# A change to a kernel

A Trainium2 kernel in raw Bass. Each change is traced through the code before it is run; then its result is given, and at the end why.

## The inputs

The reference program's inputs, by name, type and shape:

~~~text
L0_attn_x: float32 [16, 256, 256]
L0_attn_nu_log: float32 [32]
L0_attn_theta_log: float32 [32]
L0_attn_B_re: float32 [32, 256]
L0_attn_B_im: float32 [32, 256]
L0_attn_C_re: float32 [256, 32]
L0_attn_C_im: float32 [256, 32]
L0_attn_D: float32 [256]
L0_ffn_proj1: float32 [1024, 256]
L0_ffn_proj1_bias: float32 [1024]
L0_ffn_proj2: float32 [256, 1024]
L0_ffn_proj2_bias: float32 [256]
L0_ffn_gate_w: float32 [256, 8]
L1_attn_Wq: float32 [256, 3072]
L1_attn_Wkv_a: float32 [256, 128]
L1_attn_kv_norm_w: float32 [64]
L1_attn_Wkv_b: float32 [64, 4096]
L1_attn_Wo: float32 [2048, 256]
L1_ffn_base_w: float32 [256, 256]
L1_ffn_base_b: float32 [256]
L1_ffn_router_w: float32 [8, 256]
L1_ffn_router_b: float32 [8]
L1_ffn_lora_A: float32 [8, 256, 16]
L1_ffn_lora_B: float32 [8, 16, 256]
~~~

## The kernel

This version passes the check below. Parts that the changes do not touch are left out, as marked.

~~~python
import math
from contextlib import ExitStack
import numpy as np
import concourse.bass as bass
from concourse import mybir
F32 = mybir.dt.float32
F32R = mybir.dt.float32r
I32 = mybir.dt.int32
ALU = mybir.AluOpType
ACT = mybir.ActivationFunctionType
AX = mybir.AxisListType
NB = 16
T = 256
D = 256
NH = 16
NT = NB * T // 128
NC = NB // 2
LN_EPS = 1e-5
RMS_EPS = 1.1920928955078125e-07
SCALE = 1.0 / float(np.sqrt(192))
BIG = 1e30
OFF_D, OFF_B2, OFF_BB, OFF_RB, OFF_KW, OFF_END = 0, 256, 512, 768, 776, 840
MAGIC = 12582912.0
LN2_HI, LN2_LO = 0.693145751953125, 1.42860682030941723212e-6
INV_LN2 = 1.4426950408889634
ORDER = (("W", 0, 0), ("M", 0, 1), ("M", 0, 0), ("W", 0, 1), ("M", 1, 0),
         ("T", None, 0), ("T", None, 1), ("M", 1, 1), ("W", 1, 1), ("W", 1, 0))
UNITS = 10
HALF_DONE = [1 + max(i for i, (_, of, _) in enumerate(ORDER) if of in (None, h)) for h in range(2)]
LAST_ORDER = (("M", 0, 1), ("M", 0, 0), ("M", 1, 0), ("T", None, 0), ("T", None, 1), ("M", 1, 1),
              ("W", 0, 0), ("W", 1, 1), ("W", 1, 0), ("W", 0, 1))
FIRST_DONE = 1 + max(i for i, (kind, _, _) in enumerate(LAST_ORDER) if kind != "W")
EARLY = 224
TOTAL = NB * UNITS
LAG_T, LAG_V, LAG_L = 4, 6, 6
LAG_O, LAG_R, LAG_C = (7, 8), (9, 10), (10, 11)
EVAC = ((0, 0), (0, 1), (1, 0), (1, 1))
Q_AT = {2: (1, 2), 3: (3, 0), 6: (5,), 7: (7,), 9: (6, 4)}
LAST_Q_AT = {2: (1, 2), 3: (3, 0), 6: (5, 7), 7: (6,), 9: (4,)}
Q0_AT = {}
LAST_LORA, LAST_SUM, LAST_SPREAD = 152, 153, 149
FIRST_LORA, FIRST_SUM = 5, 6
KV_AT, GATE_AT, SCALE_AT, NORM_AT, YN_AT = 1, 2, 6, 0, 4
TURN_AT, TM_AT, TK_AT, LORA_AT, MISC_AT = 6, 6, 8, 8, (8, 9)
GATE_REST, FIRST_REST = 9, 22
PRODUCT_AT = 5
TURN_FIRST = (5, 13, 20, 28, 36, 44, 52)
BU_AT = (7, 14, 20, 28, 36, 44, 52, 60)
SCAN_AT = (10, 14, 20, 28, 36, 44, 52, 60)
Y_AHEAD = {8 * c + 6: c for c in range(2, NC)}
Y_BEHIND = {12: (0, 0), 13: (0, 1), 16: (1, 0), 17: (1, 1), **{8 * c + 7: (c, 1) for c in range(2, NC)}}
L0_STEPS = 70
RING = 6
SEMAPHORES = (
    *[f"x{c}" for c in range(NC)], "x0b", "ident", "const", "nuth", *[f"wu{i}" for i in range(4)], "b1",
    "wd0", "wd1", "bt", "ct", "vec", "wqr",
    "wn0", "wn1", "wm", "wo0", "wo1", "tr", "out0", "out1", "c0", "c1",
    *[f"d{i}" for i in range(3)],
    "tx", "f1", "f2", "bu", "y", "wn_t", "wo_t", "ty", "mi_t", "tk", "tm", "q", "lo", "s", "pv", "o",
    "w1h", "w2h", "bh", "xth", "gelu", "hsh", "th0", "wrh", "wnh", "wmh", "lbh", "woh",
    "yth", "tab", "mi", "kt", "qn", "gx", "mt", "th1", "p", "oth",
    "zero", "w1l", "w2l", "bl", "xtl", "hsl", "bn", "ln", "xn0", "xn", "mg", "mag", "rot", "dx", "zz", "sy", "z0", "x1a", "x1b", "xo",
    "wrl", "wnl", "wml", "lbl", "mtl", "wol", "bn1", "yn", "ytl", "kv", "kvw", "gt", "gsub", "gf", "z1", "w1",
    "st", "mx", "r", "qa", "pt", "otl", "ob",
    "gated", "clean", "par", "cs", "nu", "rr", "rt", "fill", "rl", "lr", "kr", "kvr", "n", "qq", "nw", "rs", "oc", "kwk", "kwv",
)
class Waits:
    def __init__(self, e, sems):
        self.e = e
        self.sems = sems
        self.reached = {}
    def wait_ge(self, name, value):
        if value > self.reached.get(name, 0):
            self.e.wait_ge(self.sems[name], value)
            self.reached[name] = value
def queries_at(b, m):
    return (LAST_Q_AT if b == NB - 1 else Q_AT).get(m, ())
def lora_of(n):
    b, m = divmod(n, UNITS)
    if n == FIRST_LORA:
        return 0
    return NB - 1 if n == LAST_LORA else b + 1 if m == LORA_AT and b + 1 < NB - 1 else None
def sum_of(n):
    if n in (FIRST_SUM, LAST_SUM):
        return 0 if n == FIRST_SUM else NB - 1
    return None if n in (FIRST_LORA, LAST_LORA) else lora_of(n)
def unit(n):
    b, m = divmod(n, UNITS)
    return b, *(LAST_ORDER if b == NB - 1 else ORDER)[m]
def tiles(n):
    kind = unit(n)[1]
    if kind == "T":
        at = [(q, EARLY * e + 64 * q) for e in range(2) for q in range(3)]
    else:
# ... lines 95 to 101 stand in the diff
    ]
    for n in range(STEPS):
        b, m = n // UNITS, n % UNITS
        if (d := lora_of(n)) is not None:
            js.append(("lo", d))
        if (d := due("V", n, 0)) is not None:
            if len(js) % 2:
                js.append(("pad", len(js)))
            js += [("v", 4 * d + i) for i in range(4)]
        js += [("q", u) for u in Q0_AT.get(n, ())]
        if b + 1 < NB:
            js += [("q", 8 * (b + 1) + u) for u in queries_at(b + 1, m)]
        if m == TK_AT and b + 1 < NB:
            js.append(("tk", b + 1))
        if m == TURN_AT and b + 2 < NB:
            js.append(("ty", b + 2))
        if m in MISC_AT and b + 2 < NB:
            js.append(("mi", 2 * (b + 2) + MISC_AT.index(m)))
        if m == TM_AT and b + 1 < NB:
            js.append(("tm", b + 1))
        for qt in range(2):
            if (d := due("O", n, qt)) is not None:
                js.append(("o", 2 * d + qt))
    return js
# ... lines 126 to 135 stand in the diff
def due(what, n, qt):
    for d in range(2):
        if LAST[what][d][qt] == n:
            return NB - 2 + d
    b, m = divmod(n - LAG[what][qt], UNITS)
    return b if m == UNITS - 1 and 0 <= b < NB - 2 else None
def build(nc, x, consts, rows, vecs, w1t, w2t, b1c, bt, ct, nuth, wqn, wkbt, wqr, wkva, wvbt, wo,
          baset, lorab, loraa, routert, out):
    ctx = ExitStack()
    with ctx:
        SEM = {name: ctx.enter_context(nc.semaphore(name)) for name in SEMAPHORES}
        def sb(name, shape, dt=F32, where=ctx):
            return where.enter_context(nc.sbuf_tensor(name, shape, dt))
        X = sb("X", [128, NT, D])
        CONST = sb("CONST", [128, 128 + 256 + 128 + 2])
        ident = CONST[:, 0:128]
        mask = CONST[:, 128:384]
        cosT = [CONST[:, 384 + 32 * q:384 + 32 * q + 32] for q in range(2)]
        sinT = [CONST[:, 448 + 32 * q:448 + 32 * q + 32] for q in range(2)]
        sgn = CONST[:, 512:513]
        sgnc = CONST[:, 513:514]
        VEC = sb("VEC", [128, OFF_END - OFF_BB])
        rope_c = sb("rope_c", [128, 2, 2, 32])
        rope_s = sb("rope_s", [128, 2, 2, 32])
        wq_hi = sb("wq_hi", [128, 2, NH // 2, 256], F32R)
        wq_lo = sb("wq_lo", [128, 2, NH // 2, 256], F32R)
        wm_hi = sb("wm_hi", [128, 2, 520], F32R)
        wm_lo = sb("wm_lo", [128, 2, 520], F32R)
        woe_hi = sb("woe_hi", [128, 8, D], F32R)
        LB = [sb(f"LB{i}", [128, D], F32R) for i in range(2)]
        MTL = sb("MTL", [128, 2, 128], F32R)
        st1 = sb("st1", [128, 4, 6])
        mv1 = sb("mv1", [128, 4, 2])
        rs1 = sb("rs1", [128, 6, 4])
        ri1 = sb("ri1", [128, 4], I32)
        l0 = ExitStack()
        stage = [sb(f"stage{i}", [128, 2048], F32, l0) for i in range(3)]
        stk = sb("stk", [128, 2, 512], F32, l0)
        w1h = sb("w1h", [128, 2, 1024], F32R, l0)
        w1l = sb("w1l", [128, 2, 1024], F32R, l0)
        w2h = sb("w2h", [128, 8, D], F32R, l0)
        w2l = sb("w2l", [128, 8, D], F32R, l0)
        hs = [sb(f"hs{i}", [128, 512], F32, l0) for i in range(2)]
        hh = [sb(f"hh{i}", [128, 512], F32R, l0) for i in range(3)]
        hl = [sb(f"hl{i}", [128, 512], F32R, l0) for i in range(3)]
        xh = [sb(f"xh{i}", [128, 2, 512], F32R, l0) for i in range(2)]
        xl = [sb(f"xl{i}", [128, 2, 512], F32R, l0) for i in range(2)]
        bh = sb("bh", [128, 2, 128], F32R, l0)
        bl = sb("bl", [128, 2, 128], F32R, l0)
        B1 = sb("B1", [128, 8], F32, l0)
        RR = sb("RR", [128, D], F32, l0)
        CS = sb("CS", [128, 2, T], F32, l0)
        tc, tsn = CS[:, 0, :], CS[:, 1, :]
        tci = sb("tci", [128, T], F32, l0)
        tsi = sb("tsi", [128, T], F32, l0)
        G = sb("G", [128, 2, T], F32, l0)
        g1, g2 = G[:, 0, :], G[:, 1, :]
        gs = sb("gs", [128, T], F32, l0)
        g3 = sb("g3", [128, T], F32, l0)
        Z = [sb(f"Z{i}", [128, T], F32, l0) for i in range(2)]
        xn = [sb(f"xn{i}", [128, 4, D], F32, l0) for i in range(3)]
        z0 = sb("z0", [128, 4, D], F32, l0)
        th0 = sb("th0", [128, 4, D], F32, l0)
        par = sb("par", [128, 64], F32, l0)
        pari = sb("pari", [128, 4], I32, l0)
        trig = sb("trig", [128, 16, 16], F32, l0)
        st0 = sb("st0", [128, 4, 6], F32, l0)
        mv0 = sb("mv0", [128, 4, 2], F32, l0)
        rs0 = sb("rs0", [128, 5, 4], F32, l0)
        ri0 = sb("ri0", [128, 4], I32, l0)
        VEC0 = sb("VEC0", [128, OFF_BB], F32, l0)
        l0.close()
        l1 = ExitStack()
        yh = [sb(f"yh{i}", [128, 2, T], F32R, l1) for i in range(2)]
        yl = [sb(f"yl{i}", [128, 2, T], F32R, l1) for i in range(2)]
        yn = [sb(f"yn{i}", [128, 2, D], F32, l1) for i in range(2)]
        ML = sb("ML", [128, 2, 264], F32, l1)
        MT = sb("MT", [128, 2, 128], F32R, l1)
        sq = sb("sq", [128, 2, 64], F32, l1)
        sb("gap", [128, 112], F32, l1)
# ... lines 216 to 224 left out
        KT = [sb(f"KT{i}", [128, 2, T], F32, l1) for i in range(2)]
        TR = sb("TR", [128, 2, T], F32, l1)
# ... lines 227 to 229 left out
        yh.append(sb("yh2", [128, 2, T], F32R, l1))
        yl.append(sb("yl2", [128, 2, T], F32R, l1))
        KT.append(sb("KT2", [128, 2, T], F32, l1))
# ... lines 233 to 243 left out
        PS = ctx.enter_context(nc.psum_tensor("bank", [128, 8, 512], F32))
        bank = [PS[:, i, :] for i in range(8)]
# ... lines 246 to 250 left out
        blocks = [i for kind, i in jorder if kind == "q"]
        q_nth = {i: n + 1 for n, i in enumerate(blocks)}
        turned = [i // 2 for i in blocks if i % 2]
        g_nth = {i: n + 1 for n, i in enumerate(turned)}
        n_nth = {i: n + 1 for n, i in enumerate(j // 2 for j in blocks if j % 2 == 0)}
# ... lines 256 to 259 left out
        def freed_by(kind, i):
            if kind == "q":
                return [("qa", g_nth[i // 2]) if i % 2 else ("qn", n_nth[i // 2])]
            if kind == "v":
                last = max(EVAC.index((qt, i % 4 // 2)) for qt in range(2))
                return [("oth", 4 * (i // 4) + last + 1), ("otl", 4 * (i // 4) + last + 1)]
# ... lines 266 to 303 left out
            w.wait_ge("f2", 16 * NC)
            w.wait_ge("hsl", 8 * NC)
            w.wait_ge("hsh", 8 * NC)
            w.wait_ge("bu", NC)
        def after_l0(w):
            after_mlp(w)
            w.wait_ge("xo", 2 * NC)
            w.wait_ge("th0", 2 * NC)
            w.wait_ge("dx", 2 * NC)
            w.wait_ge("ty", 2)
        def qt_free(w, n):
            if n == 0:
                after_up(w)
            elif n < 3:
                after_mlp(w)
            else:
                w.wait_ge("s", UNITS * ((n - 3) // 2) + HALF_DONE[(n - 3) % 2])
        def both_halves(b):
            first, second = sorted((2 * b + h) % 3 for h in range(2))
            return slice(first, second + 1, second - first)
        def turned_to(b, h):
            return QB if b == 0 and h else QA
        def place(e, w, b, h, heads=range(4)):
            n = 2 * b + h
            w.wait_ge("qq", g_nth[2 * n + 1])
            qt_free(w, n)
            for i in heads:
                for j in range(2):
                    at, to = 64 * (1 - i % 2) + 32 * j, 2 * (i // 2)
                    e.dma_start(QT[at:at + 32, n % 3, i % 2, :, to:to + 2, :],
                                turned_to(b, h)[32 * i:32 * i + 32, 0, j, :, :, :]).then_inc(
                                    SEM[moved(n)[0]], 16)
        block = ctx.enter_context(nc.Block())
        @block.sync
        def _(e):
            w = Waits(e, SEM)
            def load_x(c):
                e.dma_start(X[:, 4 * c:4 * c + 4, :].rearrange("p a b -> p (a b)"),
                            x[:, 4 * c * D:(4 * c + 4) * D]).then_inc(SEM[f"x{c}"], 16)
            e.dma_start(par[:, 0:2], nuth).then_inc(SEM["nuth"], 16)
            e.dma_start(X[:, 2:4, :].rearrange("p a b -> p (a b)"), x[:, 2 * D:4 * D]).then_inc(SEM["x0b"], 16)
            e.dma_start(CONST[:, 0:128], consts[:, 0:128]).then_inc(SEM["ident"], 16)
            e.dma_start(st3[:, :, 0:256], w1t[:, :, 0:256]).then_inc(SEM["wu0"], 16)
            e.dma_start(B1[:, :], b1c).then_inc(SEM["b1"], 16)
            for i in range(1, 4):
                sl = slice(256 * i, 256 * i + 256)
                e.dma_start(st3[:, :, sl], w1t[:, :, sl]).then_inc(SEM[f"wu{i}"], 16)
                if i < 3:
                    sl = slice(1024 * i - 1024, 1024 * i)
                    e.dma_start(stage[1][:, sl], w2t[:, sl]).then_inc(SEM[f"wd{i - 1}"], 16)
            load_x(1)
            e.dma_start(stk[:, 0, 0:256], bt).then_inc(SEM["bt"], 16)
            e.dma_start(CONST[:, 128:514], consts[:, 128:514]).then_inc(SEM["const"], 16)
            e.dma_start(RR[:, :], ct).then_inc(SEM["ct"], 16)
            e.dma_start(VEC0[:, :], vecs[:, 0:OFF_BB]).then_inc(SEM["vec"], 16)
            e.dma_start(VEC[:, :], vecs[:, OFF_BB:OFF_END]).then_inc(SEM["vec"], 16)
            e.dma_start(stage[2][:, :], wqr).then_inc(SEM["wqr"], 16)
            for c in range(2, NC):
                load_x(c)
            w.wait_ge("w1h", 4)
            w.wait_ge("w1l", 4)
            e.dma_start(stage[0][:, :], wqn[:, 0:2048]).then_inc(SEM["wn0"], 16)
            w.wait_ge("bh", 1)
            w.wait_ge("bl", 1)
            e.dma_start(stk[:, 0, :], wkbt[:, 0:512]).then_inc(SEM["wn0"], 16)
            w.wait_ge("w2h", 4)
            w.wait_ge("w2l", 4)
            e.dma_start(stage[1][:, :], wqn[:, 2048:4096]).then_inc(SEM["wn1"], 16)
            e.dma_start(stk[:, 1, :], wkbt[:, 512:1024]).then_inc(SEM["wn1"], 16)
            w.wait_ge("wrh", 2)
            w.wait_ge("wrl", 2)
            e.dma_start(wms[:, :, 0:128], wkva).then_inc(SEM["wm"], 16)
            e.dma_start(wms[:, :, 128:256], loraa).then_inc(SEM["wm"], 16)
            e.dma_start(wms[:, :, 256:264], routert).then_inc(SEM["wm"], 16)
            e.dma_start(wms[:, :, 264:520], baset).then_inc(SEM["wm"], 16)
            e.dma_start(lbs, lorab).then_inc(SEM["wm"], 16)
            for g in range(2):
                w.wait_ge("wn_t", 2 * g + 2)
                e.dma_start(stage[g][:, :], wo[:, g * 2048:(g + 1) * 2048]).then_inc(SEM[f"wo{g}"], 16)
                e.dma_start(stk[:, g, :], wvbt[:, g * 512:(g + 1) * 512]).then_inc(SEM[f"wo{g}"], 16)
            after_up(w)
            e.dma_start(TR[:, :, :].rearrange("p a t -> p (a t)"), rows).then_inc(SEM["tr"], 16)
            def spread(b):
                w.wait_ge("kvw", b + 1)
                if b == 0:
                    after_mlp(w)
                elif b == 1:
                    after_l0(w)
                    w.wait_ge(*moved(1))
                else:
                    w.wait_ge("pv", b - 1)
                for i in range(4):
                    for k in range(4):
                        e.dma_start(C4[b % 2][32 * i:32 * i + 32, k // 2:k // 2 + 3:2, 64 * (k % 2):64 * (k % 2) + 64],
                                    KV[b % 2][32 * k:32 * k + 32, :, 0:64]).then_inc(SEM[f"c{b % 2}"], 16)
            place(e, w, 0, 0, (0, 1))
            place(e, w, 0, 1)
            for n in range(STEPS + 2):
                b, m = n // UNITS, n % UNITS
                for u in Q0_AT.get(n - 2, ()):
                    if u % 4 == 3:
                        place(e, w, 0, u // 4)
                c, i = divmod(n - 2, UNITS)
                if 0 <= c < NB - 1:
                    for u in queries_at(c + 1, i):
                        if u % 4 == 3:
                            place(e, w, c + 1, u // 4, range(2 if c == 0 and u == 3 else 4))
                if n == 5:
                    spread(0)
                if n == 9:
                    spread(1)
                if m == SCALE_AT and 0 < b < NB - 2:
                    spread(b + 1)
                if n == LAST_SPREAD:
                    spread(NB - 1)
                for qt in range(2):
                    if (d := due("C", n - 1, qt)) is not None:
                        k = 2 * d + qt
                        w.wait_ge("oc", k + 1)
                        e.dma_start(out[:, k * D:(k + 1) * D], fo[qt][:, :]).then_inc(SEM[f"out{qt}"], 16)
            e.wait_ge(SEM["out0"], 16 * NB)
            e.wait_ge(SEM["out1"], 16 * NB)
        @block.tensor
        def _(e):
            w = Waits(e, SEM)
            def three(dst, wh, wl, mh, ml, first, last, skip=False):
                for j, (a, b) in enumerate(((wl, mh), (wh, ml), (wh, mh))):
                    i = e.matmul(dst, a, b, start=(first and j == 0), stop=(last and j == 2),
                                 skip_group_check=skip)
                return i
            def x_ready(c, k=1):
                w.wait_ge("xth", 2 * c + k + 1)
                w.wait_ge("xtl", 2 * c + k + 1)
            def l0_turn(c, k):
                w.wait_ge("xn" if c else "xn0", c + 1)
                w.wait_ge("ident", 16)
                if c:
                    w.wait_ge("xth", 2 * c + k)
                    w.wait_ge("xtl", 2 * c + k)
                for j in range(4):
                    if j == 2:
                        w.wait_ge("xn", c + 1)
                    i = e.transpose(turned_bank(c, k)[:, 128 * j:128 * j + 128],
                                    xn[c % 3][:, j, 128 * k:128 * k + 128], ident)
                i.then_inc(SEM["tx"], 1)
            def l0_first():
                sl = slice(0, 128)
                w.wait_ge("w1h", 1)
                w.wait_ge("w1l", 1)
                for k in range(2):
                    w.wait_ge("xth", k + 1)
                    e.matmul(fbank[0][:, :], w1l[:, k, sl], xh[0][:, k, :], start=(k == 0), stop=False)
                    e.matmul(fbank[0][:, :], w1h[:, k, sl], xh[0][:, k, :], start=False, stop=False)
                for k in range(2):
                    w.wait_ge("xtl", k + 1)
                    i = e.matmul(fbank[0][:, :], w1h[:, k, sl], xl[0][:, k, :], start=False, stop=(k == 1))
                i.then_inc(SEM["f1"], 1)
            def l0_up(c, hb):
                g, q, sl = 8 * c + hb, c % 2, slice(128 * hb, 128 * hb + 128)
                w.wait_ge("w1h", hb // 2 + 1)
                w.wait_ge("w1l", hb // 2 + 1)
                w.wait_ge("gelu", g - 1)
                for k in range(2):
                    x_ready(c, k)
                    i = three(fbank[g % 2][:, :], w1h[:, k, sl], w1l[:, k, sl], xh[q][:, k, :], xl[q][:, k, :],
                              k == 0, k == 1)
                i.then_inc(SEM["f1"], 1)
            def l0_down(c, hb):
                g = 8 * c + hb
                r = g % 3
                w.wait_ge("hsh", g + 1)
                w.wait_ge("hsl", g + 1)
                w.wait_ge("w2h", hb // 2 + 1)
                w.wait_ge("w2l", hb // 2 + 1)
                for half in range(2):
                    n = 2 * c + half
                    if hb == 0:
                        w.wait_ge("z0", n - 2)
                    for t in range(2):
                        sl = slice(256 * half + 128 * t, 256 * half + 128 * t + 128)
                        i = three(obank[n % 3][:, 256 * t:256 * t + 256], hh[r][:, sl], hl[r][:, sl],
                                  w2h[:, hb, :], w2l[:, hb, :], hb == 0 and t == 0, hb == 7, skip=True)
                    i.then_inc(SEM["f2"], 1)
            def l0_bu(c):
                q = c % 2
                w.wait_ge("bh", 1)
                w.wait_ge("bl", 1)
                x_ready(c)
                w.wait_ge("sy", 2 * c)
                for k in range(2):
                    i = three(ubank[:, :], bh[:, k, :], bl[:, k, :], xh[q][:, k, :], xl[q][:, k, :],
                              k == 0, k == 1)
                i.then_inc(SEM["bu"], 1)
            def l0_y(c, b):
# ... lines 498 to 528 left out
            def free_shared(kind, i):
                place = jplace[(kind, i)]
                if place >= RING:
                    for name, value in freed_by(*jorder[place - RING]):
                        w.wait_ge(name, value)
                elif place == 0:
                    x_ready(NC - 1)
                elif place < 3:
                    w.wait_ge("gelu", 8 * NC)
                elif place < 5:
                    w.wait_ge("z0", 2 * NC - 2 if place == 3 else 2 * NC - 1)
# ... lines 540 to 560 left out
                i.then_inc(SEM["mi_t"], 1)
            def l1_tk(b, bk):
                w.wait_ge("kvw", b + 1)
                w.wait_ge("kvr", b + 1)
                for j in range(2):
                    i = e.transpose(bk[:, 128 * j:128 * j + 128], KV[b % 2][:, j, :], ident)
                i.then_inc(SEM["tk"], 1)
            def l1_tm(b, bk):
                w.wait_ge("gated", b + 1)
                for j in range(2):
                    i = e.transpose(bk[:, 128 * j:128 * j + 128], ML[:, j, 128:256], ident)
                i.then_inc(SEM["tm"], 1)
            def l1_lora(b):
                bk = jof("lo", b)
                w.wait_ge("mt", b + 1)
                w.wait_ge("mtl", b + 1)
                w.wait_ge("wmh", 1)
                w.wait_ge("wml", 1)
                w.wait_ge("lbh", 1)
                w.wait_ge("lbl", 1)
                free_shared("lo", b)
                for t in range(2):
                    sl = slice(128 * t, 128 * t + 128)
                    for k in range(2):
                        three(bk[:, 256 * t:256 * t + 256], yh[b % 3][:, k, sl], yl[b % 3][:, k, sl],
                              wm_hi[:, k, 264:520], wm_lo[:, k, 264:520], k == 0 and t == 0, False, skip=True)
                for t in range(2):
                    i = three(bk[:, 256 * t:256 * t + 256], MT[:, t, :], MTL[:, t, :], LB[0][:, :], LB[1][:, :],
                              False, True, skip=True)
                i.then_inc(SEM["lo"], 1)
            def l1_q(b, u):
                bk = jof("q", 8 * b + u)
                g, rot = u // 2, u % 2
                y_ready(b)
                if rot:
                    w.wait_ge("wrh", 2)
                    w.wait_ge("wrl", 2)
                else:
                    w.wait_ge("wnh", 2 * (g // 2) + 2)
                    w.wait_ge("wnl", 2 * (g // 2) + 2)
                free_shared("q", 8 * b + u)
                cols = slice(128 * rot, 128 * rot + 128)
                for j in range(2):
                    for k in range(2):
                        i = three(bk[:, 256 * j:256 * j + 256], wq_hi[:, k, 2 * g + j, cols],
                                  wq_lo[:, k, 2 * g + j, cols], yh[b % 3][:, k, :], yl[b % 3][:, k, :],
                                  k == 0, k == 1)
                i.then_inc(SEM["q"], 1)
            def l1_s(n):
                b, kind, half, p = unit(n)
                halves = range(2) if half is None else (half,)
                w.wait_ge("kt", b + 1)
                for h in halves:
                    for g in range(2):
                        w.wait_ge("qn", n_nth[4 * b + 2 * h + g])
                    w.wait_ge(*moved(2 * b + h))
                if n < 2:
                    w.wait_ge("z0", 2 * NC)
                    w.wait_ge("sy", 2 * NC)
                w.wait_ge("mx", n - 1)
                if kind == "T":
                    at = 0
                    Q = QT[:, both_halves(b), p, :, :, :]
                    for kb in range(3):
                        to = at + 64 * (3 - kb)
                        for i in range(4):
                            j = e.matmul(sbank[n % 2][32 * i:32 * i + 32, at:to],
                                         KT[b % 3][:, p, 32 * kb:32 * kb + 32], Q[:, :, kb:3, i, :],
                                         start=True, stop=True)
                        at = to
                else:
                    Q = QT[:, (2 * b + half) % 3, p, :, :, :]
                    for q, at in tiles(n):
                        j = e.matmul(sbank[n % 2][:, at], Q[:, q, :, :].rearrange("p h c -> p (h c)"),
                                     KT[b % 3][:, p, 0:32 * q + 32], start=True, stop=True)
                j.then_inc(SEM["s"], 1)
            def l1_pv(b, blocks, units):
                first, end = blocks
                C = C4[b % 2]
                w.wait_ge("pt", UNITS * b + units)
# ... lines 641 to 648 stand in the diff
                    for i in range(4):
                        rows_ = slice(32 * i, 32 * i + 32)
                        sums = jof("v", 4 * b + i).rearrange("p (u t) -> p u t", u=2)
                        for half in range(2):
                            j = e.matmul(sums[64 * half:64 * half + 64, :, 32 * q:32 * end],
                                         C[rows_, kb // 2, at], PT[rows_, 2 * half:2 * half + 2, kb, q:end, :],
                                         start=(kb == 0), stop=(kb == end - 1), skip_group_check=True)
                j.then_inc(SEM["pv"], 1)
            def l1_out(k):
                bk, qt = jof("o", k), k % 2
                w.wait_ge("oth", evacuated(k // 2, qt))
                w.wait_ge("otl", evacuated(k // 2, qt))
                w.wait_ge("woh", 4)
                w.wait_ge("wol", 4)
                free_shared("o", k)
                for c in range(8):
                    i = three(bk[:, 0:256], oh[qt][:, c, :], ol[qt][:, c, :], woe_hi[:, c, :], woe_lo[:, c, :],
                              c == 0, c == 7)
                i.then_inc(SEM["o"], 1)
            w.wait_ge("zero", 1)
            for i in range(12):
                e.matmul(ubank[:, 0:256], hs[0][:, 0:128], hs[0][:, 0:256], start=True, stop=True)
            l0_turn(0, 0)
            l0_turn(0, 1)
            for g in range(L0_STEPS):
                if g == 56:
                    w.wait_ge("woh", 4)
                    w.wait_ge("wol", 4)
                    l1_turn(0, wbank)
                if g == 57:
                    l1_misc(0, 0, wbank)
                if g == 59:
                    w.wait_ge("mi", 1)
                    l1_misc(0, 1, wbank)
                if g == 66:
                    w.wait_ge("mt", 1)
                    w.wait_ge("mtl", 1)
                    l1_tk(0, wbank)
                if g == 0:
                    l0_first()
                elif g < 8 * NC:
                    l0_up(g // 8, g % 8)
                if g in BU_AT:
                    l0_bu(BU_AT.index(g))
                if g in Y_AHEAD:
                    l0_y(Y_AHEAD[g], 0)
                if g == 21:
                    w_nope(0, 0)
                if g == 25:
                    w_nope(0, 1)
                if g == 28:
                    w_nope(1, 0)
                if g == 30:
                    w_nope(1, 1)
                if g == 38:
                    w_o(0, 0)
                if g == 46:
                    w_o(0, 1)
                if g == 51:
                    w_o(1, 0)
                if g == 53:
                    w_o(1, 1)
                c, r = divmod(g - 6, 8)
                if r == 0 and 0 <= c < NC - 1:
                    l0_turn(c + 1, 1)
                if g in TURN_FIRST and g != 13:
                    c = TURN_FIRST.index(g)
                    l0_turn(c + 1, 0)
                if 0 <= g - 2 < 8 * NC:
                    l0_down((g - 2) // 8, (g - 2) % 8)
                if g == 65:
                    w.wait_ge("mi", 2)
                    l1_tm(0, wbank)
                    l1_q(0, 1)
                if g == 66:
                    l1_q(0, 3)
                if g == 13:
                    l0_turn(2, 0)
                if g in Y_BEHIND:
                    l0_y(*Y_BEHIND[g])
# ... lines 729 to 740 left out
            for n in range(STEPS):
                b, m = n // UNITS, n % UNITS
                if (d := lora_of(n)) is not None:
                    l1_lora(d)
                for qt in range(2):
                    if (d := due("V", n, qt)) is not None and (qt or d == NB - 1):
                        if d < NB - 1:
                            l1_pv(d, ALL_BLOCKS, UNITS)
                        else:
                            l1_pv(d, LAST_BLOCKS if qt else FIRST_BLOCKS, UNITS if qt else FIRST_DONE)
# ... lines 751 to 755 left out
                if n < TOTAL and not (n and with_next(n - 1)):
# ... lines 757 to 772 left out
                for qt in range(2):
                    if (d := due("O", n, qt)) is not None:
                        l1_out(2 * d + qt)
        @block.scalar
        def _(e):
# ... lines 778 to 853 left out
            def keys(b, bk):
# ... lines 855 to 860 left out
                else:
                    w.wait_ge("s", UNITS * (b - 2))
# ... lines 863 to 899 left out
            def latents(b, qt):
# ... lines 901 to 903 left out
                for pair in range(2):
                    i = EVAC.index((qt, pair))
                    w.wait_ge("o", 2 * (b - 1) + qt + 1)
                    if i > 1:
                        w.wait_ge("otl", 4 * b + i - 1)
# ... lines 909 to 928 left out
                    w.wait_ge("tk", b - 1)
                    w.wait_ge(f"c{b % 2}", 256 * ((b - 2) // 2 + 1))
                for t in range(2):
                    j = e.activation(KV[b % 2][:, t, 0:64], ML[:, t, 0:64], ACT.Copy, scale=rs1[:, 4, t:t + 1])
                j.then_inc(SEM["kvw"], 1)
            e.dma_start(X[:, 0:2, :].rearrange("p a b -> p (a b)"), x[:, 0:2 * D]).then_inc(SEM["x0"], 16)
            w.wait_ge("par", 1)
            e.activation(trig[:, 15, 0:1], tsn[:, 0:1], ACT.Gelu)
            w1_high(0)
            x_high(0, 0)
            x_high(0, 1)
            for g in range(L0_STEPS):
                c, r = divmod(g - 10, 8)
                if r == 0 and 2 <= c < NC:
                    l0_tanh(c, 0)
                    l0_tanh(c, 1)
                if g == 57:
                    misc(0, 0, wbank)
                if g == 59:
                    misc(0, 1, wbank)
                if g == 64:
                    gate_exp(0)
                if g == 5:
                    b_high()
                if g in (0, 2, 4):
                    w1_high(1 + g // 2)
                if g == 65:
                    mids(0, wbank)
                if g == 55:
                    y_high(0, wbank)
                if g in (1, 3, 5, 6):
                    w2_high((1, 3, 5, 6).index(g))
                if g == 38:
                    o_high(0, 0)
                if g == 46:
                    o_high(0, 1)
                if g == 51:
                    o_high(1, 0)
                if g == 53:
                    o_high(1, 1)
                if g == 64:
                    weighed(0)
                if g < 8 * NC:
                    l0_gelu(g)
                if g == 10:
                    rotated_tables()
                if g in (10, 18):
                    for half in range(2):
                        l0_tanh((g - 10) // 8, half)
                if g in (11, 12):
                    rope_high(g - 11)
                if g == 54:
                    normed(0)
                if g == 56:
                    normed(1)
                if g == 21:
                    nope_high(0, 0)
                if g == 25:
                    nope_high(0, 1)
                if g == 28:
                    nope_high(1, 0)
                if g == 30:
                    nope_high(1, 1)
                if g in TURN_FIRST:
                    c = TURN_FIRST.index(g)
                    x_high(c + 1, 0)
                c, r = divmod(g - 6, 8)
                if r == 0 and 0 <= c < NC - 1:
                    x_high(c + 1, 1)
                if g == 26:
                    m_high()
            y_high(1, jof("ty", 1))
            keys(0, wbank)
            place(e, w, 0, 0, (2, 3))
            queries(0, 0)
            queries(0, 2)
            misc(1, 0, jof("mi", 2))
            misc(1, 1, jof("mi", 3))
            queries(0, 4)
            queries(0, 6)
            for n in range(STEPS):
                b, m = n // UNITS, n % UNITS
                if n == 5:
                    place(e, w, 1, 0, (2, 3))
                c, i = b, m
                if 0 <= c < NB - 1 and i == TM_AT:
                    mids(c + 1, jof("tm", c + 1))
                c, i = b, m
                if 0 <= c < NB - 2 and i == TURN_AT:
                    y_high(c + 2, jof("ty", c + 2))
                c, i = divmod(n - 1, UNITS)
                if 0 <= c < NB - 1 and i == TK_AT:
                    keys(c + 1, jof("tk", c + 1))
                for u in Q0_AT.get(n - 1, ()):
                    if u % 2 == 0:
                        queries(0, u)
                if n == TOTAL - UNITS:
                    exps(n - 1)
                c, i = divmod(n - 1, UNITS)
                if 0 <= c < NB - 1:
                    for u in queries_at(c + 1, i):
                        if u % 2 == 0:
                            queries(c + 1, u)
                if n and (d := sum_of(n - 1)) is not None:
                    gate_tanh(d)
                if m == YN_AT and b + 2 < NB:
                    normed(b + 2)
                for qt in range(2):
                    if (d := due("L", n, qt)) is not None:
                        latents(d, qt)
                if m == SCALE_AT and b + 1 < NB:
                    weighed(b + 1)
                c, i = divmod(n - 1, UNITS)
                if 0 <= c < NB - 2 and i in MISC_AT:
                    t = MISC_AT.index(i)
                    misc(c + 2, t, jof("mi", 2 * (c + 2) + t))
                if 0 <= n - 1 < TOTAL and n != TOTAL - UNITS:
                    exps(n - 1)
                c, i = divmod(n - 1, UNITS)
                if 0 <= c < NB - 1 and i == GATE_AT:
                    gate_exp(c + 1)
        @block.vector
        def _(e):
            w = Waits(e, SEM)
            count = {"bn": 0, "ln": 0, "mg": 0, "rot": 0, "bn1": 0, "kv": 0, "gt": 0}
            def took(name, k=1):
                count[name] += k
                w.wait_ge(name, count[name])
            def rsqrt(name, v, eps, t, ti):
                full, y, a, half = t[:, 0, :], t[:, 4, :], t[:, 1, :], t[:, 3, :]
                e.tensor_scalar(half, v, eps, -0.5, ALU.add, ALU.mult).then_inc(SEM[name], 1)
                e.tensor_scalar(full, v, eps, None, ALU.add).then_inc(SEM[name], 1)
                took(name, 2)
                e.tensor_scalar(ti, full.bitcast(I32), -0.5, 1597463007.0, ALU.mult, ALU.add).then_inc(SEM[name], 1)
                took(name)
                src = ti.bitcast(F32)
                yield
                for n in range(3):
                    dst = t[:, 2, :] if n == 0 else full if n == 1 else y
                    e.tensor_tensor(a, src, src, ALU.mult).then_inc(SEM[name], 1)
                    took(name)
                    e.tensor_tensor(a, a, half, ALU.mult).then_inc(SEM[name], 1)
                    took(name)
                    yield
                    e.scalar_tensor_tensor(dst, a, 1.5, src, ALU.add, ALU.mult).then_inc(SEM[name], 1)
                    took(name)
                    src = dst
                    yield
            def l0_stats(c):
                stats, means, _, _ = norm_buffers(c)
                w.wait_ge(f"x{c}", 16)
                if c != 3:
                    w.wait_ge("xn", c)
                for i in range(4):
                    if c == 0 and i == 2:
                        w.wait_ge("x0b", 16)
                    j = e.bn_stats(stats[:, i, :], X[:, 4 * c + i, :])
                j.then_inc(SEM["bn"], 1)
                took("bn")
                for i in range(4):
                    j = e.bn_aggr(means[:, i, :], stats[:, i, :])
                j.then_inc(SEM["bn"], 1)
                count["bn"] += 1
            def l0_normed(c):
                _, means, roots, _ = norm_buffers(c)
                if c > 1:
# ... lines 1095 to 1188 left out
            def scan(c):
# ... lines 1190 to 1201 left out
                e.tensor_tensor_scan(gs[:, :], par[:, 5:6].broadcast_to([128, T]), g3[:, :], 0.0, ALU.mult,
# ... lines 1203 to 1370 left out
            def most(n):
# ... lines 1372 to 1377 left out
                if unit(n)[1] == "T":
# ... lines 1379 to 1396 left out
            def turn_weights(n):
                b, kind, h, p = unit(n)
# ... lines 1399 to 1422 left out
            def latents_low(b, qt):
                w.wait_ge("pv", b + 1 + (b == NB - 1 and qt))
                for pair in range(2):
                    w.wait_ge("o", 2 * (b - 1) + qt + 1)
                    w.wait_ge("oth", 4 * b + EVAC.index((qt, pair)) + 1)
                    e.tensor_tensor(by_head(ol[qt], pair), latent_pair(b, qt, pair),
                                    by_head(oh[qt], pair).bitcast(F32), ALU.subtract).then_inc(SEM["otl"], 1)
# ... lines 1430 to 1576 left out
            for n in range(STEPS):
                b, m = n // UNITS, n % UNITS
                for qt in range(2):
                    if (d := due("L", n, qt)) is not None:
                        latents_low(d, qt)
                c, i = divmod(n - 1, UNITS)
                if 0 <= c < NB - 2 and i == TURN_AT:
                    y_low(c + 2, jof("ty", c + 2))
                for qt in range(2):
                    if (d := due("R", n, qt)) is not None:
# ... lines 1587 to 1592 left out
                c, i = divmod(n - 1, UNITS)
# ... lines 1594 to 1604 left out
                if 0 <= n - 2 < TOTAL:
                    inverse(n - 2)
                if 0 <= n - LAG_T < TOTAL and m != LAG_T:
# ... lines 1608 to 1620 left out
                if n < TOTAL and n != LAG_T:
                    most(n)
                if m == LAG_T and n - LAG_T < TOTAL:
                    turn_weights(n - LAG_T)
        @block.gpsimd
        def _(e):
# ... lines 1627 to 1878 left out
            for n in range(STEPS):
                b, m = n // UNITS, n % UNITS
# ... lines 1881 to 1889 left out
                c, i = divmod(n - 1, UNITS)
# ... lines 1891 to 1894 left out
                for qt in range(2):
                    if (d := due("C", n, qt)) is not None:
                        residual(2 * d + qt)
                if 0 <= n - 2 < TOTAL:
                    normalise(n - 2)
def shape_constants():
# ... lines 1901 to 1906 left out
    t = (np.arange(T, dtype=np.float32)[:, None] * freqs[None, :]).astype(np.float32)
# ... lines 1908 to 1915 left out
def rotation_by_rows():
# ... lines 1917 to 1919 left out
    t = (np.arange(T, dtype=np.float32)[:, None] * freqs[None, :]).astype(np.float32)
    a = t.astype(np.float64)[:, i % 32].T
    return np.concatenate([np.cos(a), np.sin(a)], axis=1).astype(np.float32)
def kernel(**inputs):
# ... lines 1924 to 1935 left out
    bre, bim = a["L0_attn_B_re"].T, a["L0_attn_B_im"].T
    cre, cim = a["L0_attn_C_re"].T, a["L0_attn_C_im"].T
# ... lines 1938 to 1940 left out
    arrays = {
# ... lines 1942 to 1945 left out
        "w1t": chunks(a["L0_ffn_proj1"].T).reshape(128, 2, 1024),
        "w2t": chunks(a["L0_ffn_proj2"].T),
        "b1c": a["L0_ffn_proj1_bias"].reshape(8, 128).T,
# ... lines 1949 to 1958 left out
        "baset": chunks(a["L1_ffn_base_w"].T).reshape(128, 2, 256),
        "lorab": a["L1_ffn_lora_B"].reshape(128, D),
        "loraa": chunks(a["L1_ffn_lora_A"].transpose(1, 0, 2).reshape(D, 128)).reshape(128, 2, 128),
        "routert": chunks(a["L1_ffn_router_w"].T).reshape(128, 2, 8),
# ... lines 1963 to 1974 left out
    return y.reshape(128, NT, D).transpose(1, 0, 2).reshape(NB, T, D)
~~~

## The check

Each version is built for the chip and then run in the instruction-level simulator with its race detector on. The run must end, and the outputs must be finite and agree with the reference within bounds. A version can fail by a data race, a semaphore race, a deadlock, NaN or inf, wrong values, a read of memory that it has not written, or a refusal by the build. The simulator fills memory that was never written with NaN and refuses most reads of bytes that still belong to an earlier tile.

## Change 1, to the kernel above

~~~diff
--- before.py
+++ after.py
@@ -95,7 +95,9 @@
         at = [(6, 0), (7, 256)] if kind == "W" else [(3, 0), (4, 128), (5, 320)]
     return [(q, slice(i, i + 32 * q + 32)) for q, i in at]
 def with_next(n):
-    return UNITS <= n < TOTAL - 1 and unit(n)[1] == unit(n + 1)[1] == "T"
+    if not UNITS <= n < TOTAL - 1:
+        return False
+    return n % UNITS == UNITS - 2 and n < TOTAL - UNITS or unit(n)[1] == unit(n + 1)[1] == "T"
 def shared_bank_order():
     js = [
         ("q", 1), ("q", 3), ("ty", 1), ("q", 0), ("q", 5), ("q", 7), ("q", 2), ("q", 4), ("mi", 2), ("mi", 3), ("q", 6),
@@ -126,10 +128,10 @@
 ALL_BLOCKS, FIRST_BLOCKS, LAST_BLOCKS = (0, 8), (0, 6), (6, 8)
 LAST = {
     "V": ((154, 154), (160, 162)),
-    "L": ((158, 159), (163, 166)),
-    "O": ((159, 161), (165, 167)),
-    "R": ((161, 165), (166, 171)),
-    "C": ((164, 165), (168, 173)),
+    "L": ((155, 157), (164, 166)),
+    "O": ((156, 159), (165, 167)),
+    "R": ((165, 166), (167, 171)),
+    "C": ((166, 167), (168, 173)),
 }
 LAG = {"V": (LAG_V, LAG_V), "L": (LAG_L, LAG_L), "O": LAG_O, "R": LAG_R, "C": LAG_C}
 STEPS = max(LAST["C"][1]) + 1
@@ -641,8 +643,6 @@
                 w.wait_ge(f"c{b % 2}", 256 * (b // 2 + 1))
                 for i in range(4):
                     free_shared("v", 4 * b + i)
-                if blocks == LAST_BLOCKS:
-                    w.wait_ge("otl", 4 * b + 2)
                 for kb in range(end):
                     q = max(first, kb)
                     at = slice(64 * (kb % 2), 64 * (kb % 2) + 64)
~~~

### Trace

1. The diff, hunk by hunk.
   - `with_next(n)`: besides T pairs it is now true for `n % 10 == 8` with 10 <= n < 150. This touches the issue order of score units on the tensor queue, `sbank[n % 2]` and semaphores `s` and `mx`.
   - `LAST`: the L, O, R and C trips of batches 14 and 15 move. `V` stays at (154, 154) and (160, 162). This touches the ring of shared banks through `shared_bank_order`, `oh`/`ol`, `fo`, and `oth`, `otl`, `o`, `oc`.
   - `l1_pv`: the `LAST_BLOCKS` wait `otl >= 4*b + 2` is removed. This touches the four `v` banks of batch 15.

2. `with_next`, first trip. n=8 is below UNITS, so it is false. At n=18 it is true, so units 18 and 19 are issued together and `n and with_next(n - 1)` skips unit 19 in trip 19. Could they chain with a T pair? T units stand at positions 5 and 6, so 15 pairs with 16 and 18 with 19, with no overlap. Last trips: n=148 is true and n=158 is false, since 158 is not below 150. In `LAST_ORDER` the T units are at positions 3 and 4, so 153 pairs with 154.

3. Is the early unit 19 safe in its score bank? `l1_s(19)` waits `mx >= 18` and writes `sbank[1]`, last used by unit 17. That is the same wait as when it is issued in its own trip. Its `qn`, `kt` and `moved` waits concern batch 1, half 0. Unit 12 (`("M", 0, 0)`) already needed half 0, so those were met. `most(17)` belongs to vector trip 17 and asks for nothing of tensor trip 18 in the printed lines. The issuing body (757 to 772) is left out. No cycle or overwrite is visible here.

4. Ring order at the end. Let p be the even place of ("v", 56), added in trip 154. Before, o28 (trip 159) took p+4, a pad p+5, v60..v63 p+6..p+9, o29 p+10, o30 p+11 and o31 p+12. Now o28 (156) takes p+4, o29 (159) p+5, v60..v63 p+6..p+9, o30 p+10 and o31 p+11. With RING 6, v60..v63 reuse the banks of v56..v59, waiting on `oth` and `otl` of batch 14. o30 reuses o28's bank and o31 reuses o29's. `free_shared` derives its waits from the new order, so they follow the move. The `freed_by` branch for "o" is left out.

5. Can `L` of batch 14 at (155, 157) hang? `latents_low(14, 0)` waits `pv >= 15`, reached by tensor trip 154, whose `l1_pv` needs `pt >= 150`. Unit 149 is turned in vector trip 153 (149 + 4). It also waits `o >= 27`, from trip 146. For qt=1, `o >= 28` comes from trip 147. `l1_out(28)` at the end of tensor trip 156 needs evacuations of scalar and vector trips 155, and `l1_out(29)` in 159 needs those of 157. Each producer trip is earlier, so this part closes.

6. Batch 15: `latents_low(15, 0)` in trip 164 waits `o >= 29` (tensor trip 156) and qt=1 in trip 166 waits `o >= 30` (159). `l1_out(30)` is in 165 and `l1_out(31)` in 167. R(14) at (165, 166) precedes C(14) at (166, 167), R(15) at 167 precedes C at 168, and 171 precedes 173. The sync engine stores after `oc >= k + 1` in increasing k: 28, 29, 30, 31. STEPS stays 174. o30 needing R of o28 in vector trip 165 gives no visible cycle, since `latents_low(15, 0)` ran in 164. The bodies of R and C are left out.

7. The removed wait. For b=15, `l1_pv` runs twice. Trip 160 uses (0, 6) and writes columns 0:192 of each `u` in the four banks, bringing `pv` to 16. Trip 162 uses (6, 8): q = max(6, kb), so it writes columns 192:256 of each `u` in the same four banks, on partitions 0:64 and 64:128, bringing `pv` to 17. The columns differ, but banks and quadrants are the same.

8. Who reads those banks between the two? `latents_low` waits `pv >= b + 1 + (b == NB - 1 and qt)`. For qt=0 this is 16, so only the first pass is needed. It then subtracts using `latent_pair(15, 0, pair)`, the shared-bank sums. It increments `otl` to 61 and 62 for EVAC entries (0,0) and (0,1). The old wait was `otl >= 62`, exactly the end of these reads.

9. Does another wait order the second pass after them? Its remaining waits are `pt >= 160`, `c1 >= 256*8 = 2048`, and `free_shared("v", 60..63)`, which names batch 14's evacuations (`oth` and `otl` up to 60). `pt` 160 comes from turning unit 159 in vector trip 163. Under the old table `latents_low(15, 0)` was at the top of trip 163, before that turn. Under the new table it is at the top of trip 164, after it. So even the accidental order by queue position is gone.

10. Does the reverse order hold, with the reads after pass two? It would need `pv >= 17` for qt=0. The vector line gives 16, and its other waits are `o >= 29`, `oth >= 61` and `oth >= 62`. The scalar side, `latents(15, 0)`, prints `o >= 29`, with some lines left out. Scalar `exps(159)` is in trip 160, and nothing printed makes the scalar queue await pass two. `l1_out(29)` at 159 precedes both passes, so `o` does not help either.

11. Is this harmful although the bytes are disjoint? The Trainium skill's PSUM page says a TensorE write and a ScalarE or VectorE read of one bank and quadrant at the same time is a collision even at disjoint columns; the hardware does not arbitrate, and readers mostly get wrong data. The timing is close: the release of `pt` 160 starts the second pass as the vector engine moves to the qt=0 reads of the same banks. The `start=True` at kb=0 clears bits, not data, and the first sums are complete, so values by themselves stay sound. The fault is the unordered bank access.

12. Weighing. The `with_next` change and the moved trips show no cycle and keep their waits. The deleted `otl` wait leaves tensor writes and vector (and scalar) reads of the same four banks with no order either way, and the new L trip removes the order by queue position. The forecast is a PSUM bank conflict reported as a race. The residual doubt is an unseen wait for pass two in the scalar `latents` lines, which would order the vector reads through `oth`.

Verdict before the run: it fails with a data race (chance of passing: 19 in 100).

### Result

The version failed with a data race.

~~~text
PsumBankConflict: PSUM bank conflict (core 0): Activation READ(bank) and the earlier PE WRITE(bank) both use PSUM bank 6, partitions 0-31, and nothing orders them: the earlier instruction is PE instruction #5981 and engine Activation is only synchronized with PE instructions through #5964.
Prior Instruction I-7709 :  PE Matmult out=[dt.float32@bank_set+3264:[[4096, 64], [256, 2], [1, 64]]] in=[dt.float32@PT_set+704:[[8192, 32], [2048, 2], [1, 64]], dt.float32@PT_set+3328:[[8192, 32], [1, 64]]] start_tensor_calc=False stop_tensor_calc=False tile_size=(32, 64) tile_position=(0, 0) 
Current Instruction I-9842 : ACT Activation wait:S[o]>=29 out=[dt.float32r@oh0_set:[[1024, 128], [1, 512]]] in=[dt.float32@bank_set+3072:[[4096, 128], [256, 4], [1, 128]], 0, 1, 0] func=ActivationFunctionType.Copy  update:S[oth]++1
~~~

## Trying a fix

Steps 7 to 10 found it: Activation #I-9842, waiting `o` 29, reads bank 6 from 3072 for qt=0; PE #5981 (I-7709) writes from 3264, column 192, pass two. The removed `otl` wait supplies the order, since `otl` 62 follows both engines' qt=0 reads; restore that line alone.

~~~diff
--- before.py
+++ after.py
@@ -644,4 +644,6 @@
                 for i in range(4):
                     free_shared("v", 4 * b + i)
+                if blocks == LAST_BLOCKS:
+                    w.wait_ge("otl", 4 * b + 2)
                 for kb in range(end):
                     q = max(first, kb)
~~~

Pass two now starts after `otl` 62, hence after `oth` 62 and both engines' qt=0 reads. Those need `pv` 16 and `o` 29, given by tensor trips 160 and 156, so the wait in trip 162 closes no visible cycle although L(15, 0) moved to 164. The new `with_next` and LAST trips stay. The left-out R, C and unit-issuing bodies could hide a second fault; that is the main doubt. Chance of passing: 85 in 100.

The patched version passed the check.

The run confirms the repair with the moved trips and `with_next` kept; the patched version was not run on a chip. The patch cures the fault. It takes back one hunk of the change, two lines rather than one: the freedom to start the second pass during the qt=0 reads. The forecast's `pv` 16 for the Activation side rests on left-out lines of `latents`.

## Why change 1 failed

The rule is order between two engines per PSUM bank and partitions, disjoint columns included, as the message's engines, bank, partitions and offsets show. Before the change, `otl` 62 ordered the second pass, because `latents_low` waits for `oth` before each `otl`. The passing run shows that this wait suffices with the later L trip. By the Trainium skill's PSUM page, a chip would be harmed when the write and a read overlap in time (not run).

The trace in hindsight. The forecast was right. Steps 7 to 11 decided it. Step 10 rested on left-out `latents` lines; the message confirms the read's wait on `o` and the missing order with PE. Step 8 names the vector reader, while the reported one is Activation, mentioned in steps 10 and 12.

Step 3 is false in "batch 1, half 0": unit 19 is `("W", 1, 0)`, half 1, whose `moved` wait is first met by unit 14, `("M", 1, 0)`. Its conclusion stands. Step 1 says too much of batch 15: only its L and R trips of qt=0 move. The patched version keeps `with_next` and the moved trips, so the doubts of steps 3 to 6 are settled in the simulator, for all of them together and with the wait restored. Step 9 takes the `pt` increment from the left-out `turn_weights` body; whether the old queue position alone would have ordered the accesses was not run.

To carry over. When a wait between two matmul passes into the same PSUM banks is removed, check every other engine's read or write between the passes by bank and quadrant, not by column, and find the wait that orders it against the second pass.
